# First-chunk reordering of the layer-1 and layer-2 tail against the next chunk's gather transposes, dot products and weight splits, on the scalar, vector and tensor engines

A Trainium2 kernel in raw Bass, reviewed for correctness before it was run.

## The reference

~~~python
import numpy as np
import jax
import jax.numpy as jnp
def _softmax(x, axis=-1):
    return jax.nn.softmax(x, axis=axis)
def _gelu(x):
    return jax.nn.gelu(x, approximate=True)
def _silu(x):
    return jax.nn.silu(x)
def _sigmoid(x):
    return jax.nn.sigmoid(x)
def _layernorm(x, axis=-1, eps=1e-05):
    m = jnp.mean(x, axis=axis, keepdims=True)
    v = jnp.var(x, axis=axis, keepdims=True)
    return (x - m) / jnp.sqrt(v + eps)
def _scatter_add(tgt, idx, src, axis=0):
    return tgt.at[idx].add(src)
def _segment_sum(src, seg, n):
    return jax.ops.segment_sum(src, seg, n)
kernel_name = 'mk_rec_standalone_d1_rec_r8_645f4d'
def setup_inputs(seed: int=0):
    np.random.seed(seed)
    _w = jnp.asarray
    def _rec_inputs():
        import jax
        import jax.numpy as jnp
        _rk = jax.random.key(seed)
        r_dense_x = 8.7408e-05 + 1.0001 * jax.random.normal(jax.random.fold_in(_rk, 1), (512, 13), jnp.float32)
        r_sparse_x = jnp.stack([jax.random.randint(jax.random.fold_in(jax.random.fold_in(_rk, 2), 0), (512,), 0, 49999, jnp.int32), jax.random.randint(jax.random.fold_in(jax.random.fold_in(_rk, 2), 1), (512,), 0, 6250, jnp.int32), jax.random.randint(jax.random.fold_in(jax.random.fold_in(_rk, 2), 2), (512,), 0, 6250, jnp.int32), jax.random.randint(jax.random.fold_in(jax.random.fold_in(_rk, 2), 3), (512,), 0, 49998, jnp.int32), jax.random.randint(jax.random.fold_in(jax.random.fold_in(_rk, 2), 4), (512,), 1, 49999, jnp.int32), jax.random.randint(jax.random.fold_in(jax.random.fold_in(_rk, 2), 5), (512,), 1, 6250, jnp.int32), jax.random.randint(jax.random.fold_in(jax.random.fold_in(_rk, 2), 6), (512,), 0, 49995, jnp.int32), jax.random.randint(jax.random.fold_in(jax.random.fold_in(_rk, 2), 7), (512,), 1, 6250, jnp.int32), jax.random.randint(jax.random.fold_in(jax.random.fold_in(_rk, 2), 8), (512,), 0, 6250, jnp.int32), jax.random.randint(jax.random.fold_in(jax.random.fold_in(_rk, 2), 9), (512,), 3, 49999, jnp.int32), jax.random.randint(jax.random.fold_in(jax.random.fold_in(_rk, 2), 10), (512,), 2, 49998, jnp.int32), jax.random.randint(jax.random.fold_in(jax.random.fold_in(_rk, 2), 11), (512,), 0, 49997, jnp.int32), jax.random.randint(jax.random.fold_in(jax.random.fold_in(_rk, 2), 12), (512,), 0, 6250, jnp.int32), jax.random.randint(jax.random.fold_in(jax.random.fold_in(_rk, 2), 13), (512,), 0, 49999, jnp.int32), jax.random.randint(jax.random.fold_in(jax.random.fold_in(_rk, 2), 14), (512,), 1, 49994, jnp.int32), jax.random.randint(jax.random.fold_in(jax.random.fold_in(_rk, 2), 15), (512,), 2, 6250, jnp.int32), jax.random.randint(jax.random.fold_in(jax.random.fold_in(_rk, 2), 16), (512,), 1, 6250, jnp.int32), jax.random.randint(jax.random.fold_in(jax.random.fold_in(_rk, 2), 17), (512,), 0, 6250, jnp.int32), jax.random.randint(jax.random.fold_in(jax.random.fold_in(_rk, 2), 18), (512,), 1, 6250, jnp.int32), jax.random.randint(jax.random.fold_in(jax.random.fold_in(_rk, 2), 19), (512,), 0, 49998, jnp.int32), jax.random.randint(jax.random.fold_in(jax.random.fold_in(_rk, 2), 20), (512,), 1, 6250, jnp.int32), jax.random.randint(jax.random.fold_in(jax.random.fold_in(_rk, 2), 21), (512,), 1, 49997, jnp.int32), jax.random.randint(jax.random.fold_in(jax.random.fold_in(_rk, 2), 22), (512,), 3, 49998, jnp.int32), jax.random.randint(jax.random.fold_in(jax.random.fold_in(_rk, 2), 23), (512,), 2, 6250, jnp.int32), jax.random.randint(jax.random.fold_in(jax.random.fold_in(_rk, 2), 24), (512,), 2, 6250, jnp.int32), jax.random.randint(jax.random.fold_in(jax.random.fold_in(_rk, 2), 25), (512,), 2, 49998, jnp.int32)], axis=1)
        return (r_dense_x, r_sparse_x)
    r_dense_x, r_sparse_x = _rec_inputs()
    def _L0_rec_setup():
        import jax, jax.numpy as jnp
        import numpy as np
        N_FEAT = 27
        LI = np.array([i for i in range(N_FEAT) for j in range(i)])
        LJ = np.array([j for i in range(N_FEAT) for j in range(i)])
        def _mlp(x, Ws, bs):
            for W, b in zip(Ws, bs):
                x = jax.nn.relu(x @ W + b)
            return x
        key = jax.random.key(seed)
        ks = jax.random.split(key, 32)
        B, V, D = (4096, 6250, 128)
        bot = [13, 512, 256, 128]
        top = [479, 1024, 1024, 512, 256, 1]
        inp = {'dense_x': jax.random.normal(ks[0], (B, 13), dtype=jnp.float32), 'sparse_x': jax.random.randint(ks[1], (B, 26), 0, V, dtype=jnp.int64), 'emb': jax.random.normal(ks[2], (26, V, D), dtype=jnp.float32) * 0.01}
        for i in range(3):
            inp[f'bw{i}'] = jax.random.normal(ks[3 + i], (bot[i], bot[i + 1]), dtype=jnp.float32) * (1.0 / np.sqrt(bot[i]))
            inp[f'bb{i}'] = jnp.zeros((bot[i + 1],), dtype=jnp.float32)
        for i in range(5):
            inp[f'tw{i}'] = jax.random.normal(ks[8 + i], (top[i], top[i + 1]), dtype=jnp.float32) * (1.0 / np.sqrt(top[i]))
            inp[f'tb{i}'] = jnp.zeros((top[i + 1],), dtype=jnp.float32)
        return inp
    _L0_rec_all = _L0_rec_setup()
    _L0_rec_in = {k: v for k, v in _L0_rec_all.items() if k in ('emb', 'bw0', 'bb0', 'bw1', 'bb1', 'bw2', 'bb2', 'tw0', 'tb0', 'tw1', 'tb1', 'tw2', 'tb2', 'tw3', 'tb3', 'tw4', 'tb4')}
    del _L0_rec_all
    return {'r_dense_x': r_dense_x, 'r_sparse_x': r_sparse_x, 'L0_rec_emb': _L0_rec_in['emb'], 'L0_rec_bw0': _L0_rec_in['bw0'], 'L0_rec_bb0': _L0_rec_in['bb0'], 'L0_rec_bw1': _L0_rec_in['bw1'], 'L0_rec_bb1': _L0_rec_in['bb1'], 'L0_rec_bw2': _L0_rec_in['bw2'], 'L0_rec_bb2': _L0_rec_in['bb2'], 'L0_rec_tw0': _L0_rec_in['tw0'], 'L0_rec_tb0': _L0_rec_in['tb0'], 'L0_rec_tw1': _L0_rec_in['tw1'], 'L0_rec_tb1': _L0_rec_in['tb1'], 'L0_rec_tw2': _L0_rec_in['tw2'], 'L0_rec_tb2': _L0_rec_in['tb2'], 'L0_rec_tw3': _L0_rec_in['tw3'], 'L0_rec_tb3': _L0_rec_in['tb3'], 'L0_rec_tw4': _L0_rec_in['tw4'], 'L0_rec_tb4': _L0_rec_in['tb4']}
def reference(r_dense_x, r_sparse_x, L0_rec_emb, L0_rec_bw0, L0_rec_bb0, L0_rec_bw1, L0_rec_bb1, L0_rec_bw2, L0_rec_bb2, L0_rec_tw0, L0_rec_tb0, L0_rec_tw1, L0_rec_tb1, L0_rec_tw2, L0_rec_tb2, L0_rec_tw3, L0_rec_tb3, L0_rec_tw4, L0_rec_tb4):
    import jax
    import jax.numpy as jnp
    def _L0_rec_ref(dense_x, sparse_x, emb, bw0, bb0, bw1, bb1, bw2, bb2, tw0, tb0, tw1, tb1, tw2, tb2, tw3, tb3, tw4, tb4):
        import jax, jax.numpy as jnp
        import numpy as np
        N_FEAT = 27
        LI = np.array([i for i in range(N_FEAT) for j in range(i)])
        LJ = np.array([j for i in range(N_FEAT) for j in range(i)])
        def _mlp(x, Ws, bs):
            for W, b in zip(Ws, bs):
                x = jax.nn.relu(x @ W + b)
            return x
        B = dense_x.shape[0]
        bot_out = _mlp(dense_x, [bw0, bw1, bw2], [bb0, bb1, bb2])
        gathered = jnp.take_along_axis(emb[None, :, :, :], sparse_x.T[None, :, :, None].astype(jnp.int32) * 0, 0) if False else jnp.stack([emb[t][sparse_x[:, t]] for t in range(emb.shape[0])], axis=1)
        features = jnp.concatenate([bot_out[:, None, :], gathered], axis=1)
        Z = jnp.einsum('bnd,bmd->bnm', features, features)
        interact = Z[:, LI, LJ]
        x = jnp.concatenate([bot_out, interact], axis=1)
        return _mlp(x, [tw0, tw1, tw2, tw3, tw4], [tb0, tb1, tb2, tb3, tb4])
    y = _L0_rec_ref(r_dense_x, r_sparse_x, L0_rec_emb, L0_rec_bw0, L0_rec_bb0, L0_rec_bw1, L0_rec_bb1, L0_rec_bw2, L0_rec_bb2, L0_rec_tw0, L0_rec_tb0, L0_rec_tw1, L0_rec_tb1, L0_rec_tw2, L0_rec_tb2, L0_rec_tw3, L0_rec_tb3, L0_rec_tw4, L0_rec_tb4)
    return y
_drawn_inputs = setup_inputs
def setup_inputs(seed=0):
    import zlib
    import numpy as np
    out = dict(_drawn_inputs(seed))
    spreads = {'L0_rec_bb0': (0.0, 0.282),
     'L0_rec_bb1': (0.0, 0.268),
     'L0_rec_bb2': (0.0, 0.1),
     'L0_rec_tb0': (0.0, 0.1),
     'L0_rec_tb1': (0.0, 0.1),
     'L0_rec_tb2': (0.0, 0.1),
     'L0_rec_tb3': (0.0, 0.1)}
    factors = {'L0_rec_emb': 4.327}
    for name, (base, spread) in spreads.items():
        noise = np.random.default_rng([zlib.crc32(name.encode()), seed]).standard_normal(out[name].shape)
        drawn = base * np.exp(spread * noise) if base else spread * noise
        out[name] = jnp.asarray(drawn.astype(out[name].dtype))
    for name, factor in factors.items():
        out[name] = (out[name] * factor).astype(out[name].dtype)
    return out
~~~

## The kernel before

This version passed the check below.

Parts that the change does not touch are left out, as marked.

~~~python
from contextlib import ExitStack
import numpy as np
import concourse.bass as bass
from concourse import mybir
from concourse.alu_op_type import AluOpType as ALU
F32 = mybir.dt.float32
F32R = mybir.dt.float32r
I32 = mybir.dt.int32
U32 = mybir.dt.uint32
ACT = mybir.ActivationFunctionType
P = 128
BATCH, DENSE = 512, 13
CHUNKS = BATCH // P
TABLES, VOCAB, DIM = 26, 6250, 128
FEATS = TABLES + 1
QUAD = 32
HALVES = 2
HALF = P // HALVES
PER_GATHER = P // HALF
GATHERS = TABLES // PER_GATHER
LOT = 4
LOTS = -(-GATHERS // LOT)
QUADS = P // QUAD
PAIR_COLS = QUAD + FEATS
GROUPS = HALF // QUADS
BANKS = 4
BANK_GROUPS = GROUPS // BANKS
HOPS = (FEATS - 1) // 2
PAIR_TILES = 3
TILE_FEATS = FEATS // PAIR_TILES
PAIR_ROWS = TILE_FEATS * HOPS
COLS = FEATS - 1
FIRST_ROWS = 16
B0, B1, B2 = 512, 256, 128
T0, T1, T2, T3 = 1024, 1024, 512, 256
NB = 512
TOP_ROWS = T1 + T2 + 2 * T3
LO_COLS = 256
SMALL = 8
def pair_order():
    tiles = []
    for i in range(PAIR_TILES):
        for p in range(PAIR_ROWS):
# ... lines 44 to 46 left out
            elif n + h + 1 < COLS:
                a, b = n + h + 1, n
            else:
                a, b = n + 1, n + h + 1 - COLS
            tiles.append((a, b))
# ... lines 52 to 66 left out
def rec_kernel(nc, x_turned, sparse, emb, bw, small, w0_bot, w0_pairs, w1, w2, w3_in, top_rows, scratch, out):
    with ExitStack() as ctx:
        def sb(name, shape, dt=F32, scope=ctx):
            return scope.enter_context(nc.sbuf_tensor(name, shape, dt))
        def sem(name):
            return ctx.enter_context(nc.semaphore(name))
# ... lines 73 to 130 left out
        def banks(name, n=1):
            return ctx.enter_context(nc.psum_tensor(name, [P, n * NB], F32))[:]
# ... lines 133 to 174 left out
        UPPER = len(pieces)
        NEAR = UPPER - 2
# ... lines 177 to 181 left out
        PARTS = 2 * (CHUNKS - 1)
# ... lines 183 to 186 left out
        def layer3_block(c):
            return (feat_bank(0) if c == CHUNKS - 1 else turned[0])[:, 0:T3]
        def y2_half(y2, half):
            return y2[:, 2 * half:2 * half + 2, :].rearrange("p k b -> p (k b)")
# ... lines 191 to 197 left out
        GROUP_COLS = NB // BANK_GROUPS
# ... lines 199 to 202 left out
        FIRST_PACED = 36
        block = ctx.enter_context(nc.Block())
        @block.sync
        def _(sp):
# ... lines 207 to 212 left out
            sp.dma_start(v2[:], bw[2]).then_inc(s_v[2], 16)
            for n in range(UPPER):
                load_piece(n)
            def scratch_out(c, h):
                sp.wait_ge(s_za, HALVES * c + h + 1)
                sp.wait_ge(s_zd, HALVES * c + h + 1)
                for i in range(PAIR_TILES):
                    after(sp, s_pin[h][i], (16 if i < PAIR_TILES - 1 else 32) * c)
                low, mid = HALF * h, HALF * h + FIRST_ROWS
                sp.dma_start(scratch[h, 0:FIRST_ROWS], dots[low:mid]).then_inc(s_scr0[h], 16)
# ... lines 223 to 244 left out
            for c in range(CHUNKS):
# ... lines 246 to 248 left out
                if c == 0:
                    for n in range(UPPER, total):
                        load_piece(n)
                    sp.wait_ge(s_bot, 1)
                    sp.dma_start(w3r[:].rearrange("p k n -> p (k n)"), w3_in).then_inc(s_w3, 16)
                    sp.dma_start(top[:], flat(top_rows, 0, [[0, P], [1, TOP_ROWS]])).then_inc(s_top, 16)
                else:
                    write_out(c - 1)
            write_out(CHUNKS - 1)
            sp.wait_ge(s_out, 16 * CHUNKS)
        @block.gpsimd
        def _(pool):
# ... lines 261 to 320 left out
            def pace(g):
                if g < FIRST_PACED:
                    fill_pace(g)
                else:
                    chunk_pace((g - FIRST_PACED) // (HALVES * GATHERS), (g - FIRST_PACED) % (HALVES * GATHERS))
            def gather_lot(c, h, j):
# ... lines 327 to 331 left out
                        rows[:, i, :], None, table,
                        bass.IndirectOffsetOnAxis(ap=index[:, c, i:i + 1], axis=0)).then_inc(s_gather[LOTS * h + j], 16)
            for c in range(CHUNKS):
                for h in range(HALVES):
                    pool.wait_ge(s_index, min(HALVES * c + h, 2) + 1)
                    for j in range(LOTS):
                        gather_lot(c, h, j)
        @block.scalar
        def _(act):
            act.dma_start(small_in[:], small).then_inc(s_small, 16)
            def weight_hi(n):
                raw, hi, _ = pieces[n]
                act.wait_ge(s_piece[n], 16)
                nc.scalar.copy(hi, raw).then_inc(s_wh, 1)
            def feature_lot(c, h, j):
                act.wait_ge(s_ft, LOTS * (HALVES * c + h) + j + 1)
                nc.scalar.copy(*lot_out(h, j)).then_inc(s_fa, 1)
            def dots_out(c, h):
                after(act, s_scr0[h], 16 * c)
                after(act, s_scr1[h], 16 * c)
                act.wait_ge(s_z, HALVES * c + h + 1)
                nc.scalar.copy(*dot_quadrant(h, 0))
                nc.scalar.copy(*dot_quadrant(h, 1)).then_inc(s_za, 1)
            def split_hi(layer, c, half):
                act.wait_ge(s_t[layer], 2 * c + half + 1)
                nc.scalar.activation(yh[:, half, :], turned[half][:], ACT.Relu).then_inc(s_yh[layer], 1)
            def pairs_hi(c, i):
                for h in range(HALVES):
                    act.wait_ge(s_pin[h][i], (16 if i < PAIR_TILES - 1 else 32) * (c + 1))
                after(act, s_l[0], 2 * c)
                nc.scalar.copy(xh[0:PAIR_ROWS + 1, i, :], pairs[0:PAIR_ROWS + 1, i, :]).then_inc(s_xhp, 1)
            def layer2_out(c, half):
                act.wait_ge(s_t[2], 2 * c + half + 1)
                nc.scalar.activation(y2_half(y2h, half), turned[half][:, 0:T2 // 2], ACT.Relu).then_inc(s_y2h, 1)
            def layer4_out(c):
                act.wait_ge(s_l4, c + 1)
                after(act, s_out, 16 * c)
                nc.scalar.activation(y4[:], turned[1][0:1, 0:P], ACT.Relu,
                                     bias=bias4).then_inc(s_y4, 1)
            def bottom0(o):
                act.wait_ge(s_l0b, o + 1)
                nc.scalar.activation(h0T[:, o, :], bottom_banks[o][:], ACT.Relu,
                                     bias=c0[:, o:o + 1]).then_inc(s_h0, 1)
            def bottom1(o):
                act.wait_ge(s_l1b, o + 1)
                nc.scalar.activation(h1T[:, o, :], turned[o][:], ACT.Relu, bias=c1[:, o:o + 1]).then_inc(s_h1, 1)
            def bottom2():
                act.wait_ge(s_l2b, 1)
                nc.scalar.activation(botT[:], turned[0][:], ACT.Relu, bias=c2).then_inc(s_bot, 1)
            def bottom2_hi():
                act.wait_ge(s_bot, 1)
                nc.scalar.copy(botTh[:], botT[:]).then_inc(s_bh, 1)
            act.wait_ge(s_small, 16)
            for o in range(B0 // P):
                bottom0(o)
            act.wait_ge(s_ident, 1)
            nc.scalar.copy(ident_r, ident[:]).then_inc(s_identr, 1)
            for n in range(0, 5):
                weight_hi(n)
            act.wait_ge(s_pad, 1)
            feature_lot(0, 0, 0)
            for n in range(5, 7):
                weight_hi(n)
            for o in range(B1 // P):
                bottom1(o)
            bottom2()
            feature_lot(0, 0, 2)
            bottom2_hi()
            weight_hi(7)
            dots_out(0, 0)
            weight_hi(8)
            feature_lot(0, 1, 0)
            bot_part_out(act, nc.scalar.copy, 0, s_prea)
            weight_hi(9)
            bot_part_out(act, nc.scalar.copy, 2, s_prea)
            weight_hi(NEAR)
            bot_part_out(act, nc.scalar.copy, PARTS - 2, s_prea)
            feature_lot(0, 1, 2)
            bot_part_out(act, nc.scalar.copy, PARTS - 1, s_prea)
            dots_out(0, 1)
            weight_hi(NEAR + 1)
            def chunk(c):
                end = c == CHUNKS - 1
                pairs_hi(c, 0)
                pairs_hi(c, 1)
                if c > 0:
                    layer2_out(c - 1, 1)
                pairs_hi(c, 2)
                if c == 0:
                    feature_lot(1, 0, 0)
                split_hi(0, c, 0)
                if c > 0:
                    layer4_out(c - 1)
                split_hi(0, c, 1)
                if c > 0 and not end:
                    feature_lot(c + 1, 0, 0)
                if c == 0:
                    weight_hi(UPPER)
                    act.wait_ge(s_w3, 16)
                    nc.scalar.copy(w3h[:], w3r[:]).then_inc(s_w3h, 1)
                if not end:
                    feature_lot(c + 1, 0, 2)
                    if c == 0:
                        weight_hi(UPPER + 1)
                    dots_out(c + 1, 0)
                    if c == 0:
                        weight_hi(UPPER + 2)
                    feature_lot(c + 1, 1, 0)
                    if c == 0:
                        weight_hi(UPPER + 3)
                    feature_lot(c + 1, 1, 2)
                split_hi(1, c, 0)
                if not end:
                    dots_out(c + 1, 1)
                split_hi(1, c, 1)
                layer2_out(c, 0)
            for c in range(CHUNKS):
                chunk(c)
            layer2_out(CHUNKS - 1, 1)
            layer4_out(CHUNKS - 1)
        @block.vector
        def _(dve):
            nc.vector.memset(pairs[96:P, :, :], 1.0).then_inc(s_one, 1)
            dve.wait_ge(s_sparse, 16)
            def indices(n, part):
                raw, tmp = part(index_raw), part(index_tmp)
                nc.vector.tensor_scalar(tmp, raw, 0.0, float(VOCAB), ALU.is_lt, ALU.mult).then_inc(s_chain, 1)
                dve.wait_ge(s_chain, 3 * n + 1)
                nc.vector.tensor_tensor(tmp, tmp, raw, ALU.add).then_inc(s_chain, 1)
                dve.wait_ge(s_chain, 3 * n + 2)
                nc.vector.tensor_scalar(tmp, tmp, 0.0, float(VOCAB - 1), ALU.max, ALU.min).then_inc(s_chain, 1)
                dve.wait_ge(s_base, PER_GATHER)
                dve.wait_ge(s_chain, 3 * n + 3)
                nc.vector.tensor_tensor(part(index), tmp, part(index_base), ALU.add).then_inc(s_index, 1)
            indices(0, lambda t: t[:, 0, 0:GATHERS])
            indices(1, lambda t: t[:, 0, GATHERS:])
            indices(2, lambda t: t[:, 1:, :])
            nc.vector.memset(featT[:, :, :, FEATS:QUAD], 0.0).then_inc(s_pad, 1)
            def weight_lo(n):
                raw_, hi, lo = pieces[n]
                for x in range(2):
                    if n < NEAR:
                        cols = slice(x * NB, (x + 1) * NB)
                        dve.wait_ge(s_wb, 2 * n + x + 1)
                        ins = nc.vector.tensor_tensor(lo[:, cols], raw_[:, cols], acc[x], ALU.subtract)
                    else:
                        dve.wait_ge(s_wh, n + 1)
                        for at in range(x * NB, (x + 1) * NB, LO_COLS):
                            cols = slice(at, at + LO_COLS)
                            ins = nc.vector.tensor_tensor(lo[:, cols], raw_[:, cols], hi[:, cols].bitcast(F32),
                                                          ALU.subtract)
                    ins.then_inc(s_wl, 1)
            def feature_lot(c, h, j):
                dve.wait_ge(s_ft, LOTS * (HALVES * c + h) + j + 1)
                nc.vector.tensor_copy(*lot_out(h, j)).then_inc(s_fd, 1)
            def bot_feature(c, h):
                dve.wait_ge(s_bot, 1)
                at = c * P + h * HALF
                nc.vector.tensor_copy(featT[:, h, :, 0].rearrange("d (g s) -> d s g", s=QUADS),
                                      botT[:, at:at + HALF].rearrange("d (s g) -> d s g", s=QUADS)).then_inc(s_fb, 1)
            def dots_out(c, h):
                after(dve, s_scr0[h], 16 * c)
                after(dve, s_scr1[h], 16 * c)
                dve.wait_ge(s_z, HALVES * c + h + 1)
                nc.vector.tensor_copy(*dot_quadrant(h, 2))
                nc.vector.tensor_copy(*dot_quadrant(h, 3)).then_inc(s_zd, 1)
            def pairs_lo(c, i):
                dve.wait_ge(s_xhp, PAIR_TILES * c + i + 1)
                nc.vector.tensor_tensor(xl[0:PAIR_ROWS + 1, i, :], pairs[0:PAIR_ROWS + 1, i, :],
                                        xh[0:PAIR_ROWS + 1, i, :].bitcast(F32), ALU.subtract).then_inc(s_xlp, 1)
            def copy_out(layer, c, half):
                if layer == 2:
                    dve.wait_ge(s_l[2], 2 * c + half + 1)
                    cols = slice(half * T2 // 2, (half + 1) * T2 // 2)
                    nc.vector.tensor_tensor(y_evac[:, 0, cols], acc_of(c, half)[:, cols], bias2[:, cols],
                                            ALU.add).then_inc(s_e[2], 1)
                    return
                dve.wait_ge(s_l[layer], 2 * c + half + 1)
                if layer == 0 and c > 0:
                    ins = nc.vector.tensor_tensor(y_evac[:, half, :], acc_of(c, half)[:],
                                                  bot_part[:, c - 1, half * NB:(half + 1) * NB], ALU.add)
                elif layer == 0:
                    ins = nc.vector.tensor_copy(y_evac[:, half, :], acc_of(c, half)[:])
                else:
                    ins = nc.vector.tensor_tensor(y_evac[:, half, :], acc_of(c, half)[:],
                                                  bias1[:, half * NB:(half + 1) * NB], ALU.add)
                ins.then_inc(s_e[layer], 1)
            def split_lo(layer, c, half):
                dve.wait_ge(s_yh[layer], 2 * c + half + 1)
                nc.vector.scalar_tensor_tensor(out=yl[:, half, :], in0=turned[half][:], scalar=0.0,
                                               in1=yh[:, half, :].bitcast(F32), op0=ALU.max,
                                               op1=ALU.subtract).then_inc(s_yl[layer], 1)
            def w3_lo():
                dve.wait_ge(s_w3h, 1)
                for k in range(T2 // P):
                    ins = nc.vector.tensor_tensor(w3l[:, k, :], w3r[:, k, :], w3h[:, k, :].bitcast(F32), ALU.subtract)
                ins.then_inc(s_w3l, 1)
            def layer2_lo(c, half):
                dve.wait_ge(s_y2h, 2 * c + half + 1)
                nc.vector.scalar_tensor_tensor(out=y2_half(y2l, half), in0=turned[half][:, 0:T2 // 2], scalar=0.0,
                                               in1=y2_half(y2h, half).bitcast(F32), op0=ALU.max,
                                               op1=ALU.subtract).then_inc(s_y2l, 1)
            def layer3_out(c):
                dve.wait_ge(s_l[3], c + 1)
                nc.vector.tensor_tensor(y3, layer3_block(c), bias3, ALU.add).then_inc(s_y3, 1)
                dve.wait_ge(s_y3, c + 1)
                nc.vector.scalar_tensor_tensor(out=y3, in0=y3, scalar=0.0, in1=w4, op0=ALU.max, op1=ALU.mult,
                                               accum_out=y4c[:, 0:1]).then_inc(s_y4c, 1)
            for n in range(0, 3):
                weight_lo(n)
            feature_lot(0, 0, 1)
            weight_lo(3)
            weight_lo(4)
            feature_lot(0, 0, 3)
            bot_feature(0, 0)
            bot_feature(0, 1)
            weight_lo(5)
            dve.wait_ge(s_bh, 1)
            nc.vector.tensor_tensor(botTl[:], botT[:], botTh[:].bitcast(F32), ALU.subtract).then_inc(s_bl, 1)
            dots_out(0, 0)
            weight_lo(6)
            bot_part_out(dve, nc.vector.tensor_copy, 1, s_pred)
            weight_lo(7)
            feature_lot(0, 1, 1)
            weight_lo(8)
            bot_part_out(dve, nc.vector.tensor_copy, 3, s_pred)
            weight_lo(9)
            feature_lot(0, 1, 3)
            dots_out(0, 1)
            weight_lo(NEAR)
            def chunk(c):
                end = c == CHUNKS - 1
                pairs_lo(c, 0)
                if c > 0:
                    copy_out(2, c - 1, 1)
                    layer2_lo(c - 1, 0)
                pairs_lo(c, 1)
                pairs_lo(c, 2)
                if c > 0:
                    layer2_lo(c - 1, 1)
                copy_out(0, c, 0)
                if c > 0:
                    layer3_out(c - 1)
                if c == 0:
                    weight_lo(NEAR + 1)
                split_lo(0, c, 0)
                copy_out(0, c, 1)
                split_lo(0, c, 1)
                if c == 0:
                    weight_lo(UPPER)
                if not end:
                    feature_lot(c + 1, 0, 1)
                    bot_feature(c + 1, 0)
                    feature_lot(c + 1, 0, 3)
                    bot_feature(c + 1, 1)
                    if c == 0:
                        w3_lo()
                    dots_out(c + 1, 0)
                if c == 0:
                    dve.wait_ge(s_top, 16)
                copy_out(1, c, 0)
                if c == 0:
                    weight_lo(UPPER + 1)
                if not end:
                    feature_lot(c + 1, 1, 1)
                    if c == 0:
                        weight_lo(UPPER + 2)
                    feature_lot(c + 1, 1, 3)
                split_lo(1, c, 0)
                copy_out(1, c, 1)
                if not end:
                    dots_out(c + 1, 1)
                if c == 0:
                    weight_lo(UPPER + 3)
                split_lo(1, c, 1)
                copy_out(2, c, 0)
            for c in range(CHUNKS):
                chunk(c)
            copy_out(2, CHUNKS - 1, 1)
            for half in range(2):
                layer2_lo(CHUNKS - 1, half)
            layer3_out(CHUNKS - 1)
        @block.tensor
        def _(pe):
            def turn_lot(c, h, j):
                half = HALVES * c + h
                pe.wait_ge(s_gather[LOTS * h + j], 16 * lot_size(j) * (c + 1))
                if j == 0:
                    after(pe, s_za, half)
                    after(pe, s_zd, half)
                for i in range(lot_size(j)):
                    ins = nc.tensor.transpose(feat_bank(j)[:, i * P:(i + 1) * P],
                                              rows[:, h * GATHERS + LOT * j + i, :], ident[:])
                ins.then_inc(s_ft, 1)
            def dots_of(c, h):
                half = HALVES * c + h
                pe.wait_ge(s_fa, 2 * half + 2)
                pe.wait_ge(s_fd, 2 * half + 2)
                pe.wait_ge(s_fb, half + 1)
                (sample_pairs if half < HALVES * CHUNKS - 1 else single_samples)(h)
            def sample_pairs(h):
                for g in range(GROUPS):
                    for q in range(0, QUADS, 2):
                        samples = featT[:, h, QUADS * g + q:QUADS * g + q + 2, :]
                        at = g * GROUP_COLS + q * FEATS
                        ins = nc.tensor.matmul(
                            feat[QUAD * q:QUAD * q + PAIR_COLS, at:at + 2 * FEATS].rearrange("n (s m) -> n s m", s=2),
                            samples.rearrange("d s n -> d (s n)")[:, 0:PAIR_COLS], samples[:, :, 0:FEATS],
                            start=True, stop=True)
                ins.then_inc(s_z, 1)
            def single_samples(h):
                for g in range(GROUPS):
                    for q in range(QUADS):
                        sample = featT[:, h, QUADS * g + q, 0:FEATS]
                        at = g * GROUP_COLS + q * FEATS
                        ins = nc.tensor.matmul(feat[QUAD * q:QUAD * q + FEATS, at:at + FEATS], sample, sample,
                                               start=True, stop=True)
                ins.then_inc(s_z, 1)
            def product(dst, ah, al, wh, wl, first, end, lo_ready=None):
                nc.tensor.matmul(dst, ah, wh, start=first, stop=False)
                nc.tensor.matmul(dst, ah, wl, start=False, stop=False)
                if lo_ready is not None:
                    pe.wait_ge(*lo_ready)
                return nc.tensor.matmul(dst, al, wh, start=False, stop=end)
            def bot_times_w0(dst, c, half):
                at, cols = slice(c * P, (c + 1) * P), slice(half * NB, (half + 1) * NB)
                return product(dst[:], botTh[:, at], botTl[:, at], wbh[:, cols], wbl[:, cols], True, c > 0)
            def bot_parts(gs):
                for g in gs:
                    after(pe, s_pred if g % 2 else s_prea, g // 2)
                    bot_times_w0(part_banks[g], g // 2 + 1, g % 2).then_inc(s_pre, 1)
            def keep_going(bank, times):
                for _ in range(times):
                    nc.tensor.matmul(bank[:], wbh[:, 0:P], wbh[:, 0:NB], start=True, stop=True)
            def hi_back(n):
                if n == 0:
                    pe.wait_ge(s_identr, 1)
                    pe.wait_ge(s_h0, 2)
                pe.wait_ge(s_wh, n + 1)
                for x in range(2):
                    after(pe, s_wl, 2 * (n - 1) + x + 1)
                    nc.tensor.matmul(acc[x], ident_r, pieces[n][1][:, x * NB:(x + 1) * NB],
                                     start=True, stop=True).then_inc(s_wb, 1)
            def layer0(c, half, k, end=False):
                if half == 0:
                    pe.wait_ge(s_xhp, PAIR_TILES * c + k + 1)
                if (c, half) == (0, 0):
                    pe.wait_ge(s_wl, 2 * (k + 2))
                lo_ready = (s_xlp, PAIR_TILES * c + k + 1) if half == 0 else None
                n = PAIR_ROWS + (k == PAIR_TILES - 1)
                cols = slice(half * NB, (half + 1) * NB)
                ins = product(acc_of(c, half)[:], xh[0:n, k, :], xl[0:n, k, :], w0h[0:n, k, cols], w0l[0:n, k, cols],
                              k == 0 and c > 0, end, lo_ready)
                if end:
                    ins.then_inc(s_l[0], 1)
            def layer1(c, half, k, lo_ready=None):
                if (c, half) == (0, 0):
                    pe.wait_ge(s_wl, 2 * (1 + PAIR_TILES + k + 1))
                cols = slice(half * NB, (half + 1) * NB)
                src, at = k // 4, slice((k % 4) * P, (k % 4 + 1) * P)
                ins = product(acc_of(c, half)[:], yh[:, src, at], yl[:, src, at], w1h[:, k, cols], w1l[:, k, cols],
                              k == 0, k == T0 // P - 1, lo_ready)
                if k == T0 // P - 1:
                    ins.then_inc(s_l[1], 1)
            def layer2(c, half, ks, lo_ready=None):
                cols = slice(half * T2 // 2, (half + 1) * T2 // 2)
                for k in ks:
                    if c == 0:
                        pe.wait_ge(s_wl, 2 * (UPPER + k // 2 + 1))
                    src, at = k // 4, slice((k % 4) * P, (k % 4 + 1) * P)
                    ins = product(acc_of(c, half)[:, cols], yh[:, src, at], yl[:, src, at],
                                  w2h[:, k, cols], w2l[:, k, cols], k == 0, k == T1 // P - 1, lo_ready)
                    lo_ready = None
                    if k == T1 // P - 1:
                        ins.then_inc(s_l[2], 1)
            def turn(layer, c, half):
                pe.wait_ge(s_e[layer], 2 * c + half + 1)
                if layer == 0 and c == 0 and half == 0:
                    pe.wait_ge(s_prea, PARTS // 2 + 1)
                    pe.wait_ge(s_pred, PARTS // 2 - 1)
                elif layer == 0 and half == 0:
                    after(pe, s_y3, c)
                elif layer == 0:
                    after(pe, s_y4, c)
# ... lines 716 to 718 left out
                ins.then_inc(s_t[layer], 1)
            def hi_ready(layer, c, half):
                pe.wait_ge(s_yh[layer], 2 * c + half + 1)
                return s_yl[layer], 2 * c + half + 1
# ... lines 723 to 741 left out
            def layer3(c):
                if c == 0:
                    pe.wait_ge(s_w3l, 1)
                if c == CHUNKS - 1:
                    layer3_hi(c, 0)
                    turn2(c, 1)
                else:
                    pe.wait_ge(s_y2l, 2 * c + 1)
                    layer3_hi(c, 0)
                layer3_lo(c, 0)
                layer3_hi(c, 1)
                layer3_lo(c, 1)
            def layer4(c):
                pe.wait_ge(s_y4c, c + 1)
                nc.tensor.transpose(turned[1][0:1, 0:P], y4c[:, 0:1], ident[:]).then_inc(s_l4, 1)
            pe.wait_ge(s_dense, 16)
            pe.wait_ge(s_v[0], 16)
            for o in range(B0 // P):
                nc.tensor.matmul(bottom_banks[o][:], v0[:, o * P:(o + 1) * P], x0T[:], start=True,
                                 stop=True).then_inc(s_l0b, 1)
            pe.wait_ge(s_v[1], 16)
            for k in range(B0 // P):
                pe.wait_ge(s_h0, k + 1)
                for o in range(B1 // P):
                    ins = nc.tensor.matmul(turned[o][:], v1[:, k, o * P:(o + 1) * P], h0T[:, k, :],
                                           start=(k == 0), stop=(k == B0 // P - 1))
                    if k == B0 // P - 1:
                        ins.then_inc(s_l1b, 1)
                if k < 3:
                    hi_back(k)
                if k == 1:
                    pe.wait_ge(s_h0, B0 // P)
                    turn_lot(0, 0, 0)
            turn_lot(0, 0, 1)
            hi_back(3)
            pe.wait_ge(s_v[2], 16)
            for k in range(B1 // P):
                pe.wait_ge(s_h1, k + 1)
                ins = nc.tensor.matmul(turned[0][:], v2[:, k, :], h1T[:, k, :], start=(k == 0),
                                       stop=(k == B1 // P - 1))
            ins.then_inc(s_l2b, 1)
            hi_back(4)
            turn_lot(0, 0, 2)
            turn_lot(0, 0, 3)
            hi_back(5)
            dots_of(0, 0)
            hi_back(6)
            pe.wait_ge(s_bh, 1)
            pe.wait_ge(s_bl, 1)
            bot_parts(range(0, 1))
            turn_lot(0, 1, 0)
            bot_parts(range(1, 2))
            hi_back(7)
            turn_lot(0, 1, 1)
            hi_back(8)
            bot_parts(range(2, 4))
            hi_back(9)
            bot_parts(range(4, 6))
            turn_lot(0, 1, 2)
            turn_lot(0, 1, 3)
            pe.wait_ge(s_wl, 2 * (NEAR - 1) + 1)
            keep_going(acc[0], 3)
            dots_of(0, 1)
            for half in range(2):
                pe.wait_ge(s_wl, 2 * (NEAR - 1) + half + 1)
                bot_times_w0(acc_of(0, half), 0, half)
            pe.wait_ge(s_prea, PARTS // 2)
            keep_going(turned[0], 11)
            turn_lot(1, 0, 0)
            def chunk(c):
                end = c == CHUNKS - 1
                layer0(c, 0, 0)
                if c > 0:
                    turn2(c - 1, 1)
                layer0(c, 0, 1)
                layer0(c, 0, 2, end=True)
                if c > 0:
                    layer3(c - 1)
                layer0(c, 1, 0)
                layer0(c, 1, 1)
                turn(0, c, 0)
                if c > 0:
                    layer4(c - 1)
                layer0(c, 1, 2, end=True)
                layer1(c, 0, 0, hi_ready(0, c, 0))
                layer1(c, 0, 1)
                turn(0, c, 1)
                layer1(c, 0, 2)
                if not end:
                    if c > 0:
                        turn_lot(c + 1, 0, 0)
                    turn_lot(c + 1, 0, 1)
                layer1(c, 0, 3)
                layer1(c, 1, 0)
                if not end:
                    turn_lot(c + 1, 0, 2)
                    turn_lot(c + 1, 0, 3)
                layer1(c, 1, 1)
                layer1(c, 1, 2)
                layer1(c, 1, 3)
                layer1(c, 0, 4, hi_ready(0, c, 1))
                layer1(c, 0, 5)
                if not end:
                    dots_of(c + 1, 0)
                layer1(c, 0, 6)
                layer1(c, 0, 7)
                layer1(c, 1, 4)
                if not end:
                    turn_lot(c + 1, 1, 0)
                    turn_lot(c + 1, 1, 1)
                layer1(c, 1, 5)
                turn(1, c, 0)
                if not end:
                    turn_lot(c + 1, 1, 2)
                    turn_lot(c + 1, 1, 3)
                layer1(c, 1, 6)
                layer1(c, 1, 7)
                if not end:
                    dots_of(c + 1, 1)
                layer2(c, 0, range(0, 2), hi_ready(1, c, 0))
                turn(1, c, 1)
                layer2(c, 0, range(2, 4))
                layer2(c, 1, range(0, 4))
                layer2(c, 0, range(4, 8), hi_ready(1, c, 1))
                layer2(c, 1, range(4, 6))
                turn2(c, 0)
                layer2(c, 1, range(6, 8))
            for c in range(CHUNKS):
                chunk(c)
            layer3(CHUNKS - 1)
            layer4(CHUNKS - 1)
def kernel(**inputs):
    import concourse.bacc as bacc
    from concourse.bass_utils import run_bass_kernel_spmd as run
    nc = bacc.Bacc("TRN2", target_bir_lowering=False, num_devices=1)
    bw = [np.ascontiguousarray(inputs["L0_rec_bw%d" % i]) for i in range(3)]
    bb = [np.ascontiguousarray(inputs["L0_rec_bb%d" % i]) for i in range(3)]
    tw = [np.ascontiguousarray(inputs["L0_rec_tw%d" % i]) for i in range(5)]
    tb = [np.ascontiguousarray(inputs["L0_rec_tb%d" % i]) for i in range(5)]
    sparse = np.ascontiguousarray(inputs["r_sparse_x"])
    small = np.zeros((P, SMALL), np.float32)
    for at, column in ((0, bb[0]), (4, bb[1]), (6, bb[2])):
        small[:, at:at + column.size // P] = column.reshape(-1, P).T
    small[:, 7] = tb[4][0]
    arrays = {
        "in_x_turned": np.ascontiguousarray(np.asarray(inputs["r_dense_x"]).T),
        "in_sparse": np.ascontiguousarray(
            sparse.reshape(CHUNKS, HALVES, QUADS, GROUPS, GATHERS, PER_GATHER).transpose(5, 3, 2, 0, 1, 4)
            .reshape(P, CHUNKS * HALVES * GATHERS)),
        "in_emb": np.ascontiguousarray(inputs["L0_rec_emb"]),
        "in_bw0": bw[0], "in_bw1": by_partition(bw[1]), "in_bw2": by_partition(bw[2]),
        "in_small": small,
        "in_w0_bot": np.ascontiguousarray(tw[0][0:DIM]), "in_w0_pairs": pair_weights(tw[0], tb[0]),
        "in_w1": tw[1], "in_w2": by_partition(tw[2]), "in_w3": by_partition(tw[3]),
        "in_top_rows": np.concatenate([tb[1], tb[2], tb[3], tw[4].reshape(-1)]),
    }
    aps = {}
    for name, a in arrays.items():
        aps[name] = nc.dram_tensor(name, a.shape, mybir.dt.from_np(a.dtype), kind="ExternalInput").ap()
    scratch = nc.dram_tensor("pair_scratch", (HALVES, FEATS, COLS, HALF), F32, kind="Internal").ap()
    out = nc.dram_tensor("out_y", (BATCH, 1), F32, kind="ExternalOutput").ap()
    rec_kernel(nc, aps["in_x_turned"], aps["in_sparse"], aps["in_emb"], [aps["in_bw%d" % i] for i in range(3)],
               aps["in_small"], aps["in_w0_bot"], aps["in_w0_pairs"], aps["in_w1"], aps["in_w2"], aps["in_w3"],
               aps["in_top_rows"], scratch, out)
    result = run(nc, [arrays], core_ids=[0])
    return result.results[0]["out_y"]
~~~

## The change

In chunk 0 the second half of chunk 1's gathered rows and the last pieces of `w2` arrive late, so the tensor engine should not stand waiting for them. The change starts layer 2 as soon as the first half of layer 1 has been turned and split, and spreads `turn_lot(1, 1, 2)`, `turn_lot(1, 1, 3)` and `dots_of(1, 1)` between layer-2 products. The scalar engine moves `split_hi(1, 0, 0)` forward. The vector engine moves `split_lo(1, 0, 0)` and `copy_out(1, 0, 1)` ahead of `weight_lo(UPPER + 2)` to feed that order, and later chunks keep the old schedule.

~~~diff
--- before.py
+++ after.py
@@ -438,10 +438,12 @@
                         weight_hi(UPPER + 2)
                     feature_lot(c + 1, 1, 0)
                     if c == 0:
                         weight_hi(UPPER + 3)
+                        split_hi(1, c, 0)
                     feature_lot(c + 1, 1, 2)
-                split_hi(1, c, 0)
+                if c > 0:
+                    split_hi(1, c, 0)
                 if not end:
                     dots_out(c + 1, 1)
                 split_hi(1, c, 1)
                 layer2_out(c, 0)
@@ -593,17 +595,22 @@
                 if c == 0:
                     weight_lo(UPPER + 1)
                 if not end:
                     feature_lot(c + 1, 1, 1)
-                    if c == 0:
-                        weight_lo(UPPER + 2)
+                if c == 0:
+                    split_lo(1, c, 0)
+                    copy_out(1, c, 1)
+                    weight_lo(UPPER + 2)
                     feature_lot(c + 1, 1, 3)
-                split_lo(1, c, 0)
-                copy_out(1, c, 1)
-                if not end:
+                    weight_lo(UPPER + 3)
                     dots_out(c + 1, 1)
-                if c == 0:
-                    weight_lo(UPPER + 3)
+                else:
+                    if not end:
+                        feature_lot(c + 1, 1, 3)
+                    split_lo(1, c, 0)
+                    copy_out(1, c, 1)
+                    if not end:
+                        dots_out(c + 1, 1)
                 split_lo(1, c, 1)
                 copy_out(2, c, 0)
             for c in range(CHUNKS):
                 chunk(c)
@@ -850,19 +857,31 @@
                     turn_lot(c + 1, 1, 0)
                     turn_lot(c + 1, 1, 1)
                 layer1(c, 1, 5)
                 turn(1, c, 0)
-                if not end:
+                if c == 0:
+                    layer1(c, 1, 6)
+                    layer1(c, 1, 7)
+                    layer2(c, 0, range(0, 2), hi_ready(1, c, 0))
                     turn_lot(c + 1, 1, 2)
+                    layer2(c, 0, range(2, 4))
                     turn_lot(c + 1, 1, 3)
-                layer1(c, 1, 6)
-                layer1(c, 1, 7)
-                if not end:
+                    layer2(c, 1, range(0, 2))
                     dots_of(c + 1, 1)
-                layer2(c, 0, range(0, 2), hi_ready(1, c, 0))
-                turn(1, c, 1)
-                layer2(c, 0, range(2, 4))
-                layer2(c, 1, range(0, 4))
+                    turn(1, c, 1)
+                    layer2(c, 1, range(2, 4))
+                else:
+                    if not end:
+                        turn_lot(c + 1, 1, 2)
+                        turn_lot(c + 1, 1, 3)
+                    layer1(c, 1, 6)
+                    layer1(c, 1, 7)
+                    if not end:
+                        dots_of(c + 1, 1)
+                    layer2(c, 0, range(0, 2), hi_ready(1, c, 0))
+                    turn(1, c, 1)
+                    layer2(c, 0, range(2, 4))
+                    layer2(c, 1, range(0, 4))
                 layer2(c, 0, range(4, 8), hi_ready(1, c, 1))
                 layer2(c, 1, range(4, 6))
                 turn2(c, 0)
                 layer2(c, 1, range(6, 8))
~~~

## The check

The check is the build for the chip, then a run in the instruction-level simulator with its race detector on. The run must end, and the outputs must be finite and agree with the reference within bounds. The ways it can end:

A. it passes
B. a data race: two accesses to the same memory (SBUF, PSUM or DRAM) that nothing orders, a PSUM bank conflict among them
C. a semaphore race: a wait that different increments can meet, or an increment or clear that is not ordered with a wait and can change what the wait sees
D. deadlock or hang: instructions wait on each other for ever, whether the build finds the cycle, the simulator stops, or the run times out
E. NaN or inf turns up in an output or on the way
F. wrong values: finite, but they differ from the reference by more than the check allows
G. a read of memory that was never written or still holds another tile's data, or an access out of bounds
H. the build refuses the kernel: no space, an operand or instruction that the hardware rules do not allow, or a check of the builder such as low-precision accumulation
I. the chip stops the program with an error

## The review, before the run

Synchronisation is by hand, so every moved instruction must keep each edge that its old position gave it and that its conflicting accesses still need. Only `c == 0` changes; the `else` branches reproduce the old order for chunks 1 to 3.

**Accumulator bank `acc_of(0, 1)` (least trusted).** Layer 1, half 1 ends in this bank with `layer1(c, 1, 7)`, which raises `s_l[1]` to 2. The vector engine then reads the whole bank in `copy_out(1, 0, 1)` and raises `s_e[1]` to 2. Layer 2, half 1 reuses columns 256:512 of the same bank, and its k = 0 product has `start=True`.

In the old order `turn(1, c, 1)` stood before `layer2(c, 1, range(0, 4))`. Its `pe.wait_ge(s_e[layer], 2 * c + half + 1)` is `s_e[1] >= 2`, and it protected the read. In the new order `layer2(c, 1, range(0, 2))` precedes both `dots_of(c + 1, 1)` and `turn(1, c, 1)`.

The tensor-engine waits between `turn(1, 0, 0)` and that write, with `UPPER` = 12 from the shapes (1 + 3 + 8 pieces), are:
- `turn(1, 0, 0)` itself: `s_e[1] >= 1`, which covers only half 0.
- `layer2(0, 0, 0..1)`: `s_yh[1] >= 1`, `s_wl >= 26`, `s_yl[1] >= 1`. The last comes from `split_lo(1, 0, 0)`, which stands just before `copy_out(1, 0, 1)` on the vector engine.
- `turn_lot(1, 1, 2)` and `turn_lot(1, 1, 3)`: only `s_gather`. In the old program these transposes preceded `layer1(0, 1, 7)`, so their gathers cannot depend on `copy_out(1, 0, 1)`, or the old version would have hung.
- `layer2(0, 0, 2..3)`: `s_wl >= 28`, that is `weight_lo(UPPER + 1)`, also before the copy.
- `layer2(0, 1, 0..1)`: `s_wl >= 26` again.

None implies that `copy_out(1, 0, 1)` has finished. The first wait that would is in `dots_of(1, 1)`: `s_fd >= 8` needs `feature_lot(1, 1, 3)`, which follows the copy. It comes one call too late. A tensor-engine write and a vector-engine read of one PSUM bank are therefore unordered. The Trainium skill's PSUM page says such a pair must be semaphore-guarded by bank and quadrant, since the hardware does not arbitrate.

By time the copy probably ends first: about ten matmuls and five transposes lie between the `s_yl` wait and the write, against one 512-column PSUM read. Values would then be right, but nothing enforces it. The hidden body of `acc_of` cannot help, because both uses pass the same arguments (0, 1).

**`acc_of(0, 0)`.** Layer 2 half 0 follows `turn(1, 0, 0)`, which waits for `copy_out(1, 0, 0)`. Safe.

**`yh`, `yl`.** `split_hi(1, 0, 0)` overwrites half 0 after `s_t[1] >= 1`. That turn follows `layer1(0, 1, 5)`, and k = 0..3 of both halves are read earlier. Half 1 waits for `s_t[1] >= 2`, after `layer1(0, 1, 7)`. Safe.

**`y_evac`, `turned`.** `copy_out(1, 0, 1)` needs `s_l[1] >= 2`, after `turn(0, 0, 1)` has read its half. Both `turned` banks are rewritten only after the `s_yh`/`s_yl` waits of their splits. Safe.

**`feat` and `featT`.** `turn_lot(1, 1, 0)` keeps its `s_za` and `s_zd` waits. `dots_of(1, 1)` waits for `s_fa >= 8`, `s_fd >= 8`, `s_fb >= 4`, so every lot has been evacuated. Safe.

**Counts.** `weight_lo` still runs in order 12, 13, 14, 15, two increments each. Each `feature_lot`, `split` and `dots_out` still runs once per chunk and half, in order.

**Deadlock.** `split_lo(1, 0, 0)` needs `split_hi(1, 0, 0)`, which needs `weight_hi(15)` and `turn(1, 0, 0)`; neither needs `weight_lo(14)` in visible code. `dots_of(1, 1)` needs lots whose transposes are already issued. `turn(1, 0, 1)` needs a copy already runnable. No cycle, unless the hidden `load_piece(15)` waits for `weight_lo(14)`.

**Shapes, dtypes, numerics.** Operands are unchanged and each accumulation keeps its k order.

A 9%, B 83%, C 2%, D 3%, E 0.5%, F 1%, G 0.5%, H 0.5%, I 0.5%.

Forecast: B

## The result

The version failed with a data race.

~~~text
PsumBankConflict: PSUM bank conflict (core 0): PE WRITE(acc1) and the earlier DVE READ(acc1) both use PSUM bank 1, partitions 0-31, and nothing orders them: the earlier instruction is DVE instruction #84 and engine PE is only synchronized with DVE instructions through #83. Two engines may not access one 2048-byte PSUM bank within the same 32-partition quadrant at the same time, reads included and whether or not their bytes overlap (here partitions 0-127 on DVE and 0-127 on PE): the bank is one single-ported RAM per partition and the hardware does not arbitrate. On trn2 the NEFF runs to completion and NRT reports TRAINIUM_NC_ERROR_TYPE_PSUM_COLLISION (NRT_EXEC_COMPLETED_WITH_ERR, code 1004), a colliding read can return corrupted data and a colliding Activation or DVE write is mostly dropped; measured for every pairing of a PE write, an Activation read or write and a DVE read or write in one block, clean across quadrants and across banks. Order the two with a semaphore wait, or put them on different banks. (neuron-cc's scheduler fences such pairs, in a pass concourse does not run; Tile serializes the accesses to each PSUM bank.)
Prior Instruction I-983 : DVE TensorTensor wait:S[layer1_done]>=2 out=[dt.float32@y_evac_set+512:[[1024, 128], [1, 512]]] in=[dt.float32@acc1_set:[[512, 128], [1, 512]], dt.float32@top_set+512:[[2048, 128], [1, 512]]] op=AluOpType.add  update:S[layer1_copied]++1
Current Instruction I-1590 :  PE Matmult wait:S[weight_lo_halves]>=26 out=[dt.float32@acc1_set+256:[[512, 128], [1, 256]]] in=[dt.float32r@w2h_set+256:[[4096, 128], [1, 256]], dt.float32r@y_split_set:[[2048, 128], [1, 128]]] start_tensor_calc=True stop_tensor_calc=False tile_size=(128, 128) tile_position=(0, 0) 
~~~

## The repair

A later version passed the same check. Against the failing version:

~~~diff
--- before.py
+++ after.py
@@ -661,21 +661,21 @@
                     pe.wait_ge(*lo_ready)
                 return nc.tensor.matmul(dst, al, wh, start=False, stop=end)
             def bot_times_w0(dst, c, half):
                 at, cols = slice(c * P, (c + 1) * P), slice(half * NB, (half + 1) * NB)
                 return product(dst[:], botTh[:, at], botTl[:, at], wbh[:, cols], wbl[:, cols], True, c > 0)
             def bot_parts(gs):
                 for g in gs:
                     after(pe, s_pred if g % 2 else s_prea, g // 2)
                     bot_times_w0(part_banks[g], g // 2 + 1, g % 2).then_inc(s_pre, 1)
-            def keep_going(bank, times):
+            def keep_going(bank, times, w=wbh):
                 for _ in range(times):
-                    nc.tensor.matmul(bank[:], wbh[:, 0:P], wbh[:, 0:NB], start=True, stop=True)
+                    nc.tensor.matmul(bank[:], w[:, 0:P], w[:, 0:NB], start=True, stop=True)
             def hi_back(n):
                 if n == 0:
                     pe.wait_ge(s_identr, 1)
                     pe.wait_ge(s_h0, 2)
                 pe.wait_ge(s_wh, n + 1)
                 for x in range(2):
                     after(pe, s_wl, 2 * (n - 1) + x + 1)
                     nc.tensor.matmul(acc[x], ident_r, pieces[n][1][:, x * NB:(x + 1) * NB],
                                      start=True, stop=True).then_inc(s_wb, 1)
@@ -859,18 +859,19 @@
                 layer1(c, 1, 5)
                 turn(1, c, 0)
                 if c == 0:
                     layer1(c, 1, 6)
                     layer1(c, 1, 7)
                     layer2(c, 0, range(0, 2), hi_ready(1, c, 0))
                     turn_lot(c + 1, 1, 2)
                     layer2(c, 0, range(2, 4))
                     turn_lot(c + 1, 1, 3)
+                    pe.wait_ge(s_e[1], 2 * c + 2)
                     layer2(c, 1, range(0, 2))
                     dots_of(c + 1, 1)
                     turn(1, c, 1)
                     layer2(c, 1, range(2, 4))
                 else:
                     if not end:
                         turn_lot(c + 1, 1, 2)
                         turn_lot(c + 1, 1, 3)
                     layer1(c, 1, 6)
@@ -879,18 +880,20 @@
                         dots_of(c + 1, 1)
                     layer2(c, 0, range(0, 2), hi_ready(1, c, 0))
                     turn(1, c, 1)
                     layer2(c, 0, range(2, 4))
                     layer2(c, 1, range(0, 4))
                 layer2(c, 0, range(4, 8), hi_ready(1, c, 1))
                 layer2(c, 1, range(4, 6))
                 turn2(c, 0)
                 layer2(c, 1, range(6, 8))
+                if c == 0:
+                    keep_going(acc_of(1, 0), 5, w0h[:, 0, :])
             for c in range(CHUNKS):
                 chunk(c)
             layer3(CHUNKS - 1)
             layer4(CHUNKS - 1)
 def kernel(**inputs):
     import concourse.bacc as bacc
     from concourse.bass_utils import run_bass_kernel_spmd as run
     nc = bacc.Bacc("TRN2", target_bir_lowering=False, num_devices=1)
     bw = [np.ascontiguousarray(inputs["L0_rec_bw%d" % i]) for i in range(3)]
~~~

## Which parts matter

Each of these was run through the same check:

- only the part of the repair at lines 670 to 672 (from `def keep_going(bank, times):`) of the failing version: failed with a data race, as before
- only the part of the repair at lines 868 to 868 (from `layer2(c, 1, range(0, 2))`) of the failing version: passed the check

## Why

The fault is the new chunk-0 order on the tensor engine. It puts `layer2(c, 1, range(0, 2))` ahead of `dots_of(c + 1, 1)` and `turn(1, c, 1)`.

Both instructions in the message can be read off the code.
- **The earlier one** is a DVE TensorTensor with `wait:S[layer1_done]>=2`. It reads all 512 columns of `acc1` and `top_set+512`, and writes `y_evac_set+512`. That is `copy_out(1, 0, 1)`: the wait is 2·0 + 1 + 1 = 2, and the last operand is the second half of `bias1`.
- **The later one** is a PE Matmult with `start_tensor_calc=True` and `wait:S[weight_lo_halves]>=26`. It writes 256 columns at `acc1_set+256`. That is the first product of `layer2(0, 1, range(0, 2))`, k = 0: `2 * (UPPER + k // 2 + 1)` is 26 with `UPPER` = 12.

In the version before, `turn(1, c, 1)` came first. Its `pe.wait_ge(s_e[layer], 2 * c + half + 1)` is `s_e[1] >= 2`, which `copy_out(1, 0, 1)` raises. That wait was needed for the transposes, and it also kept layer 2 half 1 from overwriting the bank while it was being read. Moving layer 2 ahead of the turn removed the second protection.

What the tensor engine waits for before the write does not replace it.
- `turn(1, 0, 0)` waits only for `s_e[1] >= 1`.
- `layer2(0, 0, ...)` waits for `s_yh[1] >= 1`, for `s_yl[1] >= 1`, and for `s_wl` up to 28, which is `weight_lo(UPPER + 1)`.
- `turn_lot(1, 1, 2)` and `turn_lot(1, 1, 3)` wait for `s_gather`.

The last vector instruction these cover is `split_lo(1, 0, 0)`. It stands directly before `copy_out(1, 0, 1)`, which agrees with the message: the read is DVE instruction #84 and PE is synchronized "through #83". The next wait that covers the copy is `s_fd >= 8` inside `dots_of(1, 1)`, one call after the write.

The repair that counts is the single line `pe.wait_ge(s_e[1], 2 * c + 2)` before `layer2(c, 1, range(0, 2))`. Alone, it passed the check. It is a cure and does not merely quiet the checker. In chunk 0, `s_e[1]` reaches 2 only through `copy_out(1, 0, 1)`, and the increment sits on the reading instruction itself. The wait adds no cycle: the copy needs `s_l[1] >= 2` from `layer1(0, 1, 7)`, and the split before it needs results of `turn(1, 0, 0)`. Both come earlier on the tensor engine.

The new parameter `w=wbh` of `keep_going` has nothing to do with the fault. Alone it failed as before, since existing calls keep the old operand.

The call `keep_going(acc_of(1, 0), 5, w0h[:, 0, :])` at the end of chunk 0 comes after the reported write and adds no wait. `layer0(1, 0, 0)` later starts its bank afresh because `k == 0 and c > 0`. That call alone was not run, but the one-line run passes without it.

The evidence does not settle whether the read and the write would overlap in time, nor what the outputs of the failing version would have been. The reported failure is the missing order.

## On a chip

It could do harm: the Trainium skill's PSUM page and the tool message both say that a PE write and a DVE access in one bank and quadrant are not arbitrated by the hardware, that a collision ends with status 1004, and that colliding reads can return wrong data. Such a collision needs the two to overlap in time. By the code, ten matmuls and five transposes lie between the `s_yl` wait and the write, so an overlap is not certain, and no chip run is shown.

## The review in hindsight

The review was right in letter, bank and instruction pair. The deciding step was listing every tensor-engine wait between `turn(1, 0, 0)` and the first write of layer 2 half 1, and asking which vector instruction each one proves finished: "None implies that `copy_out(1, 0, 1)` has finished." It then found the first wait that would, `s_fd >= 8` in `dots_of(1, 1)`, and saw that it comes "one call too late".

Deriving `UPPER` = 12 gave the `s_wl >= 26` that the message prints on the matmul. It also separated likely timing from enforced order: the copy "probably ends first", yet "nothing enforces it". The count of ten matmuls and five transposes holds.

The deadlock point was left open on the hidden `load_piece(15)`. The one-line repair run ended normally with the same reordered splits, so no such cycle exists there.

## What to carry to other kernels

When an instruction is moved ahead of a call that begins with a semaphore wait, list every buffer that wait protected, not only the one the call itself reads. For a PSUM bank used again by the next layer, find the wait that proves the evacuating read has finished and check that it precedes the first new write. A wait on the vector instruction just before that read does not cover the read. An expected gap of many instructions is not an order; put an explicit wait on the evacuation's own semaphore before the write.
